# A change to a kernel

A Trainium2 kernel in raw Bass. Each change is traced through the code before it is run; then its result is given, and at the end why.

## The inputs

From the reference program:

~~~python
kernel_name = 'mk_lm_tower_d1_tok_ids4096_r4_9bf0c8'
~~~

The reference program's inputs, by name, type and shape:

~~~text
x: int32 [4, 512]
L0_tok_A: float32 [16, 50257]
L0_tok_B: float32 [1024, 16]
L0_attn_Wqk_w: float32 [256, 1024]
L0_attn_Wqk_b: float32 [256]
L0_attn_Wv_w: float32 [128, 1024]
L0_attn_Wv_b: float32 [128]
L0_attn_Wo_w: float32 [1024, 128]
L0_attn_Wo_b: float32 [1024]
L0_ffn_gate_q: int32 [3584, 1024]
L0_ffn_gate_s: float32 [3584, 8]
L0_ffn_up_q: int32 [3584, 1024]
L0_ffn_up_s: float32 [3584, 8]
L0_ffn_down_q: int32 [1024, 3584]
L0_ffn_down_s: float32 [1024, 28]
~~~

## The kernel

This version passes the check below. Parts that the changes do not touch are left out, as marked.

~~~python
from contextlib import ExitStack
import concourse.bass as bass
from concourse import mybir
ALU = mybir.AluOpType
ACT = mybir.ActivationFunctionType
AX = mybir.AxisListType
F32 = mybir.dt.float32
F16 = mybir.dt.float16
BF16 = mybir.dt.bfloat16
I32 = mybir.dt.int32
P = 128
def lm_tower_kernel(nc, ids, A_T, B_T, wqkv_T, qkv_b, wo_T, wo_b, gu_q, gu_s, dn_q, dn_s, out):
    NT = ids.shape[1]
    R, D = B_T.shape
    HD = wo_T.shape[0]
    H = 8
    E = HD // H
    KD = D // P
    NB = 4
    TB = NT // NB
    S = TB * P
    IT = gu_q.shape[0]
    NBLK = gu_s.shape[0]
    HALF = D // 2
    EPS = 1e-5
    TERMS = 6
    KS = TERMS * E
    KX = KS + 3
    KM = KS + 2
    HG = 4
    VC = 32
    XS = 1024.0
    ctx = ExitStack()
    with ctx:
        def sb(name, shape, dt):
            return ctx.enter_context(nc.sbuf_tensor(name, shape, dt))
        def sem(name):
            return ctx.enter_context(nc.semaphore(name))
# ... lines 39 to 51 left out
        gs = hres[:, NT - 1, D // 2:D // 2 + 2 * IT * KD].rearrange("p (t m k) -> p t m k", t=IT, m=2)
        acc = hres[:, :, :].rearrange("p a c -> p (a c)").rearrange("p (h t) -> p h t", h=KD)
        oT = sb("oT", [P, 2, P], F32)
        identf = sb("identf", [P, P], F32)
        identb = sb("identb", [P, P], BF16)
# ... lines 57 to 69 left out
        nparts = sb("nparts", [P, 2, 2, TB], BF16)
# ... lines 71 to 74 left out
        smax = sb("smax", [P, 4], F32)
        smaxT = sb("smaxT", [2, P], F32)
        M = sb("M", [R, R], F32)
# ... lines 78 to 82 left out
        BT = flat[0:R, 3072:4096]
        BcT = flat[0:R, 4096:5120]
        Bs = hres[:, NT - 1, 0:D // 2].bitcast(BF16)
        MC = 3 * HD
        Ms = sums[:, 768:768 + MC // 2].bitcast(BF16)
        lowTs = sums[:, D:2 * D].bitcast(BF16)
# ... lines 89 to 92 left out
        def res(n):
            return hres[:, 9, S:2 * S] if n == 0 else hres[:, 4, 0:S]
# ... lines 95 to 97 left out
        woT = zflat[:, 0:D]
        lowTs0 = zflat[:, D:2 * D].bitcast(BF16)
        lstack = hres[:, NT - 2, 0:NT * KX // 2].bitcast(BF16).rearrange("p (n c) -> p n c", n=NT)
# ... lines 101 to 124 left out
        ds_ld = hres[0:IT, NT - 14, :]
        qkd = nc.dram_tensor("qkd", (NB, 2, 3, P, S), BF16, kind="Internal").ap()
        hkeep = nc.dram_tensor("hkeep", (NT * P, D), F32, kind="Internal").ap()
        xwords = xT[:, 0:2].rearrange("p b k j s -> p (b k j s)").bitcast(F32)
        def stages(n):
            return sums[:, 5 * D:5 * D + S] if n % 2 else tz[:, 0, :]
        def htile(t):
            if t < 5:
                return flat[:, (3 + t) * D:(4 + t) * D]
            if t < TB * 2:
                return sums[:, (t - 4) * D:(t - 3) * D]
            return xwords[:, (t - 2 * TB) * D:(t - 2 * TB + 1) * D]
        banks = ctx.enter_context(nc.psum_tensor("banks", [P, 8, 512], F32))
        def bank(i, n=1):
            return banks[:, i, :] if n == 1 else banks[:, i:i + n, :]
        def bankb(i):
            return banks[:, i, :].bitcast(BF16)
        ids_in = sem("ids_in")
# ... lines 143 to 145 left out
        wo_in = sem("wo_in")
        bo_in = sem("bo_in")
        sall_in = sem("sall_in")
# ... lines 149 to 168 left out
        smax_made = sem("smax_made")
# ... lines 170 to 180 left out
        lstackT_ps = sem("lstackT_ps")
        lowTs_made = sem("lowTs_made")
# ... lines 183 to 198 left out
        nparts_made = sem("nparts_made")
        maxrow_ps = sem("maxrow_ps")
        maxrow_made = sem("maxrow_made")
# ... lines 202 to 207 left out
        o_made = sem("o_made")
# ... lines 209 to 219 left out
        dsT_ps = sem("dsT_ps")
# ... lines 221 to 242 left out
        def tiles(slot, lag):
            for s in range(NT + lag):
                slot(s, s, 0)
        def tile_live(r, lag):
            return lag <= r < NT + lag
        NU = NB * H
        NG = NU // HG
        PV_LAG = 6
        OUT_LAG = PV_LAG + HG
        def heads(slot):
            for u in range(NU + OUT_LAG):
                slot(u)
        def exps(u):
            return (exa, exb)[u // HG % 2][:, u % HG]
        def live(u, lag):
            return lag <= u < NU + lag
        def group_out(u):
            return u >= OUT_LAG and (u - OUT_LAG) % HG == 0
        CELLS = 2 * IT
        HEAD, BODY, TURNS = 4, 4, 12
        HALVES = 2 * KD
        DRING = 4
        def schedule(eng, slot):
            for s in range(HEAD):
                slot(s, s, s // 2)
            with eng.Fori(0, TURNS) as i:
                for r in range(HEAD, HEAD + BODY):
                    slot(i * BODY + r, r, i * 2 + r // 2)
            for s in range(HEAD + TURNS * BODY, CELLS + 2):
                slot(s, s, s // 2)
        def has_cell(r):
            return 0 <= r < CELLS
        def gap_down(r, q):
            c = r - 2 if q < KD else r - 1
            if not has_cell(c):
                return None
            return c, (q + KD if q < KD else q - KD)
        def tail_tile(x):
            return x // 16 * 8 + x % 8, x // 8 % 2
        def tail_of(r, q):
            return (r - CELLS) * 16 + q
        def dve_tile(x):
            if x < 16:
                return x % 4 == 3
            return x % 2 == 1 or x >= 28
        def dve_tiles(x):
            return sum(dve_tile(y) for y in range(x))
        def load_stack(eng, i, h0, h1, signal):
            b, x = i // 2, i % 2
            eng.wait_ge(qk_out[i % 2], 16 * (b + 1))
            dst = (qT, kT)[x][:, b * H + h0:b * H + h1, :]
            for r, j in enumerate(((0, 0, 0, 1, 1, 2), (0, 1, 2, 0, 1, 0))[x]):
                eng.dma_start(dst[r * E:(r + 1) * E], qkd[b, x, j].rearrange("(h e) s -> e h s", h=H)[:, h0:h1, :])\
                    .then_inc(signal, 16)
        block = ctx.enter_context(nc.Block())
        def stand(eng):
            eng.sem_inc(waited, 1)
        @block.sync
        def _(sp):
            sp.dma_start(ids_sb[:, :], ids).then_inc(ids_in, 16)
            sp.dma_start(BT, B_T).then_inc(BT_in, 16)
            sp.dma_start(wqkv, wqkv_T.rearrange("(k p) n -> p k n", p=P)).then_inc(wqkv_in, 16)
            sp.dma_start(brow[:, 0, 0:3 * HD], qkv_b).then_inc(bias_in, 16)
            sp.dma_start(hres[:, NT - 1, D // 2:D // 2 + 2 * IT * KD].rearrange("p (b c) -> p b c", b=NBLK),
                         gu_s.rearrange("b p c -> p b c")).then_inc(sall_in, 16)
            sp.dma_start(ds_ld, dn_s).then_inc(sall_in, 16)
            sp.dma_start(bo[:, 0, :], wo_b.partition_broadcast(1)).then_inc(bo_in, 16)
            sp.dma_start(woT, wo_T).then_inc(wo_in, 16)
            sp.wait_ge(chain, 4)
            for g, j in enumerate((0, 1, 2, 0, 1, 0)):
                sp.dma_start(Bs[g * R:(g + 1) * R, :], Bparts[:, j, :]).then_inc(Bs_in, 16)
            sp.wait_ge(ones2_set, 1)
            sp.dma_start(kT[KS:KM, :, :], ones2[:, :].unsqueeze(1).broadcast_to([2, NU, S])).then_inc(ones_in, 16)
            sp.wait_ge(chain, 8)
            for j in range(3):
                sp.dma_start(Ms[KS + j:KS + j + 1, :], bparts[:, j, :]).then_inc(Ms_in, 16)
            def store_parts(i):
                if i < 2:
                    sp.wait_ge(part30_made, i + 1)
                else:
                    sp.wait_ge(part3_made, i - 1)
                sp.dma_start(qkd[i // 2, i % 2].rearrange("j p s -> p j s"), part[:, i % 2, :, :])\
                    .then_inc(qk_out[i % 2], 16)
            store_parts(0)
            store_parts(1)
            load_stack(sp, 0, 0, 4, qk_in[0])
            for i in range(2):
                load_stack(sp, i, 4, 8, qk_in0b)
            store_parts(2)
# ... lines 332 to 334 left out
            for b in range(2, NB):
                for i in range(2 * b, 2 * b + 2):
                    store_parts(i)
                if b == 2:
                    sp.wait_ge(boparts_made, 1)
                    for j in range(3):
                        sp.dma_start(Bs[KS + j:KS + j + 1, :], boparts[:, j, :]).then_inc(Bsb_in, 16)
                for i in range(2 * b, 2 * b + 2):
                    load_stack(sp, i, 0, H, qk_in[b])
            def load(n, odd, src):
                if not isinstance(n, int) or n >= 2:
                    sp.wait_ge(cast_made, n - 1)
                    stand(sp)
                sp.dma_start(qst[:, odd, :], src).then_inc(q_in[odd], 16)
            def load_tile(i, a):
                load(i * 3 + 2, a, dn_q[i])
                load(i * 3 + 3, 1 - a, gu_q[i + 1, 0])
                load(i * 3 + 4, a, gu_q[i + 1, 1])
            load(0, 0, gu_q[0, 0])
            load(1, 1, gu_q[0, 1])
            for t in range(NT):
                sp.wait_ge(h_made, t + 1)
                sp.dma_start(hkeep[t * P:(t + 1) * P, :], hres[:, t, :]).then_inc(hkeep_out, 16)
            with sp.Fori(0, IT // 2 - 1) as i:
                for a in range(2):
                    load_tile(i * 2 + a, a)
            load_tile(IT - 2, 0)
            load(3 * IT - 1, 1, dn_q[IT - 1])
            sp.wait_ge(hkeep_out, 16 * NT)
            for t in range(2 * TB):
# ... lines 365 to 379 left out
        def _(pool):
            pool.memset(identf[:, :], 0.0).then_inc(ident_step, 1)
            pool.memset(identb[:, :], 0.0).then_inc(ident_step, 1)
            pool.wait_ge(ident_step, 2)
            for m in (identf, identb):
                pool.affine_select(out=m[:, :], in_=m[:, :], compare_op=ALU.not_equal, fill=1.0, base=0,
                                   pattern=[[-1, P]], channel_multiplier=1).then_inc(ident_step, 1)
            pool.memset(mhalf[:, :], -0.5).then_inc(mhalf_set, 1)
            pool.wait_ge(mhalf_set, 1)
            def gather(t0, t1):
                for t in range(t0, t1):
                    pool.indirect_dma_start(out=low[:, t, :], out_offset=None, in_=A_T,
                                            in_offset=bass.IndirectOffsetOnAxis(ap=ids_sb[:, t:t + 1], axis=0))\
                        .then_inc(low_in[t // TB], 16)
            def rstd1(b):
                pool.wait_ge(var1_made, b + 1)
                v = rs1[:, b * TB:b * TB + TB]
                pool.tensor_tensor(v, v, mhalf[:, b * TB:b * TB + TB], ALU.pow).then_inc(rstd1_made, 1)
            def low_part(i):
                pool.wait_ge(part2_made, i + 1)
                pool.tensor_tensor(part[:, i % 2, 2, :], res(i % 2), part[:, i % 2, 1, :],
                                   ALU.subtract).then_inc(part3_made, 1)
            pool.wait_ge(ids_in, 16)
            gather(0, 8)
            rstd1(0)
            gather(8, NT)
            rstd1(1)
            rstd1(2)
            low_part(2)
            low_part(3)
            rstd1(3)
            pool.wait_ge(Bs_in, 16 * TERMS)
            vc = vx.rearrange("p t b h c -> p (t b h) c")
            pool.memset(vc[:, :, E:E + 1], 1.0).then_inc(vx_ones, 1)
            pool.memset(vc[:, :, E + 1:VC], 0.0).then_inc(vx_ones, 1)
            def head_slot(u):
                if live(u, 1):
                    m, np_ = nmax[:, (u - 1) % 2, :], nparts[:, (u - 1) % 2]
                    pool.wait_ge(max_made, u * 2)
                    if u >= 3:
                        pool.wait_ge(maxrow_ps, u - 2)
                    pool.tensor_copy(np_[:, 0, :], m).then_inc(nparts_made, 1)
                    pool.wait_ge(nparts_made, 2 * u - 1)
                    pool.tensor_tensor(np_[:, 1, :], m, np_[:, 0, :], ALU.subtract).then_inc(nparts_made, 1)
                if 1 <= u <= 6 and (u - 1) % 3 < 2:
                    low_part(4 + (u - 1) // 3 * 2 + (u - 1) % 3)
            heads(head_slot)
            def cast(n, odd, dst):
                pool.wait_ge(q_in[odd], (n // 2 if isinstance(n, int) else n[0]) * 16 + 16)
                stand(pool)
                pool.tensor_copy(dst, qst[:, odd, :]).then_inc(cast_made, 1)
            def set_scales(i, a):
                stand(pool)
                pool.tensor_copy(cur[:, a, :], tab[:, i, :] if isinstance(i, int) else
                                 tab[:, bass.ds(i, 1), :].rearrange("p a c -> p (a c)")).then_inc(cur_set, 1)
            def slot(s, r, i):
# ... lines 436 to 449 left out
                if r % 2 == 0:
# ... lines 451 to 453 left out
                    if r < CELLS - 2:
                        if r >= 2:
                            pool.wait_ge(gate_ps, s * HALVES)
                        cast(i * 3 + 3 if isinstance(i, int) else ((i - a) // 2 * 3 + 1 + (3 * a + 1) // 2,), 1 - a,
                             wgu[:, 1 - a, 0, :])
                elif r < CELLS - 2:
                    if r >= 2:
                        pool.wait_ge(up_ps, (s - 1) * HALVES)
# ... lines 462 to 493 left out
                pool.wait_ge(stage_made, n + 1)
                pool.tensor_tensor(hv, hv, stages(n), ALU.add).then_inc(pool_out, 1)
        @block.scalar
        def _(act):
            act.wait_ge(BcT_ps, 1)
            act.activation(Bc[:, :, :, :], bank(6)[:, 0:KD * R].rearrange("p (k e) -> p k e", k=KD).unsqueeze(2)
                           .broadcast_to([P, KD, TERMS, R]), ACT.Copy).then_inc(Bc_made, 1)
            def copy_lowT(b):
                act.wait_ge(lowT_ps, b + 1)
                if b >= 2:
                    act.wait_ge(y_ps, b - 1)
                act.activation(lowT[:, b % 2, :], bank(4 + b % 2)[0:R], ACT.Copy).then_inc(lowT_made, 1)
            def copy_stack(n, dst, c0, c, k):
                act.wait_ge(lstackT_ps, n + 1)
                act.activation(dst[0:KX, c0:c0 + c], bankb(k)[0:KX, 0:c], ACT.Copy).then_inc(lowTs_made, 1)
            def high(i, k):
                act.wait_ge(qkv_ps, i // 2 * 3 + i % 2 + 1)
                if i >= 2:
                    act.wait_ge(qk_out[i % 2], 16 * (i // 2))
                act.activation(part[:, i % 2, 0, :], bank(k), ACT.Copy).then_inc(part1_made, 1)
            def mid(i):
                act.wait_ge(res1_made, i + 1)
                act.activation(part[:, i % 2, 1, :], res(i % 2), ACT.Copy).then_inc(part2_made, 1)
            copy_lowT(0)
            copy_lowT(1)
            copy_stack(0, lowTs, 0, S, 6)
            high(0, 2)
            high(1, 7)
            mid(0)
            mid(1)
            copy_lowT(2)
            load_stack(act, 1, 0, 4, qk_in[0])
            copy_stack(1, lowTs, S, S, 6)
            high(2, 2)
            high(3, 7)
            mid(2)
            mid(3)
            copy_lowT(3)
            copy_stack(2, lowTs, 2 * S, S, 6)
            copy_stack(3, lowTs, 3 * S, S, 6)
            def head_slot(u):
                if group_out(u):
                    g = (u - OUT_LAG) // HG
                    act.wait_ge(pv_ps, g + 1)
                    if g:
                        act.wait_ge(oq_ps, g)
                    act.activation(oraw[:, :], bank(7), ACT.Copy).then_inc(oraw_made, 1)
                if live(u, 2) and u >= 2 + 2 * HG:
                    act.wait_ge(pv_ps, (u - 2 - 2 * HG) // HG + 1)
                if u == 6:
                    act.wait_ge(boparts_made, 1)
                    act.wait_ge(Ms_in, 48)
                    act.wait_ge(ones_in, 16)
                elif u == 8:
                    act.wait_ge(part3_made, 2 * NB - 2)
                elif u == 9:
                    act.wait_ge(Bsb_in, 48)
                if 1 <= u <= 6 and (u - 1) % 3 < 2:
                    mid(4 + (u - 1) // 3 * 2 + (u - 1) % 3)
                for k in range(TB):
                    if live(u, 2):
                        act.wait_ge(scoreT_ps, (u - 2) * TB + k + 1)
                        act.activation(exps(u - 2)[:, k, :], bank(4 + k % 2), ACT.Exp).then_inc(ex_made, 1)
                    if k == 1 and live(u, 1):
                        act.wait_ge(maxrow_ps, u)
                        act.activation(qT[KS:KM, u - 1, :], bank(6)[KS:KM, :], ACT.Copy).then_inc(maxrow_made, 1)
                if u < 6 and u % 3 < 2:
                    high(4 + u // 3 * 2 + u % 3, 7)
                if u == 0:
                    act.wait_ge(dsT_ps, 1)
                    act.wait_ge(spow_step, 9)
                    act.activation(tab[:, :, 2 * KD:3 * KD].rearrange("p t h -> p h t"),
                                   bank(5)[:, 0:KD * IT].rearrange("p (h t) -> p h t", h=KD), ACT.Copy,
                                   scale=spow[:, 7:8].bitcast(F32)).then_inc(dtab_made, 1)
                    copy_stack(4, lowTs0, 0, 2 * S, 4)
                elif u == 1:
                    copy_stack(5, lowTs0, 2 * S, 2 * S, 5)
            heads(head_slot)
            def slot(s, r, i):
                a = r // 2 % 2
                if has_cell(r):
# ... lines 575 to 577 left out
                    for k in range(KD - 1):
                        act.wait_ge(gate_ps, s * HALVES + 2 * k + 2)
                        act.activation(bank(0, 2), bank(0, 2), ACT.Copy, scale=cur[:, a, k:k + 1])\
                            .then_inc(gate_scaled, 1)
                        act.wait_ge(up_ps, s * HALVES + 2 * k + 2)
                        act.activation(bank(2, 2), bank(2, 2), ACT.Copy, scale=cur[:, a, KD + k:KD + k + 1])\
                            .then_inc(up_scaled, 1)
                    for h in range(2):
# ... lines 586 to 590 left out
            def norm_slot(s, r, i):
                if tile_live(r, 0):
                    if r >= 2:
                        act.wait_ge(wo_ps, s - 1)
                    act.wait_ge(oT_ps, s + 1)
                    act.activation(oT[:, r % 2, :], bank(r % 2)[:, 0:HD], ACT.Copy).then_inc(oT_made, 1)
                if tile_live(r, 3):
                    t, b = (r - 3) % TB, i + (r - 3) // TB
                    for j in range(2):
                        act.wait_ge(xsT_ps, s * 2 - 5 + j)
                        act.activation(xT[:, b, 4 * j:4 * j + 4, 0, t * P:(t + 1) * P],
                                       bank(6 + j).rearrange("p (k s) -> p k s", k=4),
                                       ACT.Copy).then_inc(xhi_made, 1)
                if tile_live(r, 1):
                    act.wait_ge(st2_made, s)
                    stand(act)
                    act.activation(hres[:, i * TB + (r - 1), :].rearrange("p (a c) -> p a c", a=2),
                                   bank(2 + 2 * ((r - 1) % 2), 2), ACT.Copy).then_inc(h_made, 1)
            tiles(norm_slot, 4)
            schedule(act, slot)
            for n, x in enumerate([x for x in range(2 * NT) if not dve_tile(x)]):
# ... lines 612 to 614 left out
                if n >= 2:
                    act.wait_ge(pool_out, n - 1)
                act.activation(stages(n), bank(x % 4), ACT.Copy).then_inc(stage_made, 1)
        @block.vector
        def _(dve):
            done = [0]
            def link(ins):
                done[0] += 1
                ins.then_inc(chain, 1)
                dve.wait_ge(chain, done[0])
            def fill(stack, parts):
                last = None
                for j, (a, c) in enumerate(((0, 3), (3, 5), (5, 6))):
                    last = dve.tensor_copy(stack[:, :, a:c, :],
                                           parts(j).unsqueeze(2).broadcast_to([P, stack.shape[1], c - a, E]))
                return last
            dve.wait_ge(ident_step, 4)
            dve.tensor_reduce(gmask[:, :], identf[:, :].rearrange("p (g e) -> p g e", e=R), AX.X, ALU.add)\
                .then_inc(mask_step, 1)
            dve.wait_ge(mask_step, 1)
# ... lines 635 to 639 left out
            dve.wait_ge(BT_in, 16)
            dve.tensor_reduce(bmean[:, :], BT, AX.X, ALU.add).then_inc(Bc_step, 1)
            dve.wait_ge(Bc_step, 1)
            dve.tensor_scalar(bmean[:, :], bmean[:, :], 1.0 / D, None, ALU.mult).then_inc(Bc_step, 1)
# ... lines 644 to 647 left out
                                          op1=ALU.subtract))
            link(dve.tensor_copy(Bparts[:, 1, :], Bres))
            link(dve.tensor_tensor(Bparts[:, 2, :], Bres, Bparts[:, 1, :], ALU.subtract))
            dve.memset(ones2[:, :], 1.0).then_inc(ones2_set, 1)
            dve.wait_ge(bias_in, 16)
            link(dve.tensor_copy(bparts[:, 0, :], brow[:, 0, :]))
            link(dve.tensor_tensor(brow[:, 1, :], brow[:, 0, :], bparts[:, 0, :], ALU.subtract))
            link(dve.tensor_copy(bparts[:, 1, :], brow[:, 1, :]))
            link(dve.tensor_tensor(bparts[:, 2, :], brow[:, 1, :], bparts[:, 1, :], ALU.subtract))
            dve.wait_ge(M_ps, 1)
            dve.tensor_copy(M[:, :], bank(2)[0:R, 0:R]).then_inc(M_made, 1)
            dve.memset(lstack[:, :, KS:KX], 1.0).then_inc(lstack_ones, 1)
            def split_M():
                dve.wait_ge(qkv_M_ps, 1)
                dve.wait_ge(mask_step, 4)
                dve.tensor_copy(Mpart[:, 0, :], bank(7)[0:KS, 0:MC]).then_inc(Ms_step, 1)
                dve.wait_ge(Ms_step, 1)
                dve.scalar_tensor_tensor(out=Mres, in0=Mpart[:, 0, :], scalar=rmask[0:KS, 0:1],
                                         in1=bank(7)[0:KS, 0:MC], op0=ALU.mult, op1=ALU.add).then_inc(Ms_step, 1)
                dve.wait_ge(Ms_step, 2)
                dve.tensor_copy(Mpart[:, 1, :], Mres).then_inc(Ms_step, 1)
                dve.wait_ge(Ms_step, 3)
                dve.scalar_tensor_tensor(out=Ms[0:KS, :], in0=Mpart[:, 1, :], scalar=rmask[0:KS, 1:2], in1=Mres,
                                         op0=ALU.mult, op1=ALU.add).then_inc(Ms_step, 1)
            def low_stack(src, t0, n):
                lv = lstack[:, t0:t0 + n, 0:KS].rearrange("p n (r e) -> p n r e", r=TERMS)
                lp, lr = lpart[:, :, t0:t0 + n, :], lres[:, t0:t0 + n, :]
                link(dve.tensor_copy(lp[:, 0], src[:, t0:t0 + n, :]))
                link(dve.tensor_tensor(lr, src[:, t0:t0 + n, :], lp[:, 0], ALU.subtract))
                link(dve.tensor_copy(lp[:, 1], lr))
                for a, c, j in ((0, 3, 0), (3, 5, 1)):
                    dve.tensor_copy(lv[:, :, a:c, :], lp[:, j].unsqueeze(2).broadcast_to([P, n, c - a, R]))
                dve.tensor_tensor(lv[:, :, 5, :], lr, lp[:, 1], ALU.subtract).then_inc(lstack_made, 1)
            def var1(b):
                n0, v = b * TB, rs1[:, b * TB:b * TB + TB]
                dve.wait_ge(y_ps, b + 1)
                dve.wait_ge(low_in[b], 16 * TB)
                link(dve.tensor_tensor(yl[:, n0:n0 + TB, :], bank(min(b, 1))[:, n0 * R:(n0 + TB) * R]
                                       .rearrange("p (n r) -> p n r", n=TB), low[:, n0:n0 + TB, :], ALU.mult))
                link(dve.tensor_reduce(v, yl[:, n0:n0 + TB, :], AX.X, ALU.add))
                link(dve.tensor_scalar(v, v, 0.0, 4.0 / D, ALU.max, ALU.mult))
                dve.tensor_scalar(v, v, EPS, None, ALU.add).then_inc(var1_made, 1)
            def scaled_stack(b):
                n0 = b * TB
                dve.wait_ge(rstd1_made, b + 1)
                link(dve.scalar_tensor_tensor(out=lowx[:, n0:n0 + TB, :], in0=low[:, n0:n0 + TB, :], scalar=2.0,
                                              in1=rs1[:, n0:n0 + TB].unsqueeze(2).broadcast_to([P, TB, R]),
                                              op0=ALU.mult, op1=ALU.mult))
                low_stack(lowx[:, :, :], n0, TB)
            def low_part(i):
                dve.wait_ge(part2_made, i + 1)
                dve.tensor_tensor(part[:, i % 2, 2, :], res(i % 2), part[:, i % 2, 1, :],
                                  ALU.subtract).then_inc(part30_made, 1)
            def residue(i, k):
                if i >= 4:
                    dve.wait_ge(part3_made, i - 3)
                dve.wait_ge(part1_made, i + 1)
                dve.tensor_tensor(res(i % 2), bank(k), part[:, i % 2, 0, :], ALU.subtract).then_inc(res1_made, 1)
            def values(b, k):
                if b == 0:
                    dve.wait_ge(Bs_in, 16 * TERMS)
                dve.wait_ge(qkv_ps, b * 3 + 3)
                dve.tensor_scalar(vx[:, :, b, :, 0:E], bank(k).rearrange("p (t h e) -> p t h e", t=TB, h=H),
                                  float(HD) ** -0.5, None, ALU.mult).then_inc(v_made, 1)
            var1(0)
            dve.wait_ge(sall_in, 32)
            dve.memset(smax[:, :], 0.0).then_inc(smax_made, 1)
            dve.wait_ge(smax_made, 1)
            for m in range(2):
                x = dve.tensor_reduce(smax[:, m:m + 1], gs[:, :, m, :], AX.XY, ALU.max, apply_absolute_value=True)
            x.then_inc(smax_made, 1)
            scaled_stack(0)
            split_M()
            residue(0, 2)
            residue(1, 7)
            low_part(0)
            low_part(1)
            values(0, 0)
            var1(1)
            dve.wait_ge(smaxT_ps, 1)
            dve.reduce_max(smax[0:2, 2:3], bank(3)[0:2, 256:256 + P], AX.X).then_inc(smaxT_step, 1)
            dve.wait_ge(smaxT_step, 1)
            dve.tensor_copy(smaxT[:, :], smax[0:2, 2:3].broadcast_to([2, P])).then_inc(smaxT_step, 1)
            scaled_stack(1)
            var1(2)
# ... lines 733 to 735 left out
            dve.wait_ge(spow_step, 1)
            dve.tensor_scalar(sexp[:, 0:2], sexp[:, 0:2], 64, None, ALU.max).then_inc(spow_step, 1)
            dve.wait_ge(spow_step, 2)
            dve.tensor_tensor(sexp[:, 6:7], sexp[:, 0:1], sexp[:, 1:2], ALU.add).then_inc(spow_step, 1)
            dve.wait_ge(spow_step, 3)
            dve.tensor_scalar(sexp[:, 7:8], sexp[:, 6:7], -114, 1, ALU.add, ALU.max).then_inc(spow_step, 1)
            dve.tensor_scalar(sexp[:, 5:6], sexp[:, 6:7], -1, 347, ALU.mult, ALU.add).then_inc(spow_step, 1)
            dve.wait_ge(spow_step, 5)
            dve.tensor_scalar(sexp[:, 7:8], sexp[:, 7:8], 254, None, ALU.min).then_inc(spow_step, 1)
            dve.tensor_scalar(sexp[:, 5:6], sexp[:, 5:6], 1, 254, ALU.max, ALU.min).then_inc(spow_step, 1)
            dve.wait_ge(spow_step, 7)
            dve.tensor_single_scalar(spow[:, 5:6], sexp[:, 5:6], 23, ALU.logical_shift_left).then_inc(spow_step, 1)
# ... lines 748 to 754 left out
            def bo_parts(n):
                if n == 0:
                    dve.wait_ge(bo_in, 16)
                    dve.wait_ge(Ms_in, 48)
                    link(dve.tensor_copy(boparts[:, 0, :], bo[:, 0, :]))
                elif n == 1:
                    link(dve.tensor_tensor(bo[:, 1, :], bo[:, 0, :], boparts[:, 0, :], ALU.subtract))
                elif n == 2:
                    link(dve.tensor_copy(boparts[:, 1, :], bo[:, 1, :]))
                else:
                    dve.tensor_tensor(boparts[:, 2, :], bo[:, 1, :], boparts[:, 1, :], ALU.subtract)\
                        .then_inc(boparts_made, 1)
            def scale_table(n):
                gk = gs[:, :, :, :].rearrange("p t m k -> p (t m) k")
                tv = tab[:, :, 0:2 * KD].rearrange("p t (m k) -> p t m k", m=2)
                low_ = rfloor.unsqueeze(2).broadcast_to([P, 2 * IT, KD])
                if n:
                    dve.wait_ge(tab_step, n)
                if n == 0:
                    x = dve.tensor_reduce(rfloor, gk, AX.X, ALU.max, apply_absolute_value=True)
                elif n == 1:
                    x = dve.tensor_scalar(rfloor, rfloor, 2.0 ** -40, 2.0 ** -100, ALU.mult, ALU.max)
# ... lines 777 to 796 left out
            def head_slot(u):
                if 8 <= u < 18:
                    scale_table(u - 8)
                if group_out(u - 1):
                    g = (u - 1 - OUT_LAG) // HG
                    oq = bank(6).rearrange("p (t j c) -> p t j c", t=TB, j=HG)
                    c0 = g * HG * E
                    ov = o_sb.rearrange("p t b c -> p t (b c)")[:, :, c0:c0 + HG * E]
                    dve.wait_ge(oq_ps, g + 1)
                    dve.reciprocal(rden[:, :, :], oq[:, :, :, E]).then_inc(rden_made, 1)
                    dve.wait_ge(rden_made, g + 1)
                    dve.tensor_tensor(ov.rearrange("p t (j e) -> p t j e", j=HG), oq[:, :, :, 0:E],
                                      rden[:, :, :].unsqueeze(3).broadcast_to([P, TB, HG, E]), ALU.mult)\
                        .then_inc(o_made, 1)
                for a in range(2):
                    if live(u, 0):
                        if a == 0 and u >= 2:
                            dve.wait_ge(nparts_made, 2 * (u - 1))
                        dve.wait_ge(score_ps, u * 2 + a + 1)
                        dve.reduce_max(nmax[:, u % 2, 2 * a:2 * a + 2], bank(2 * a, 2), AX.X, negate=True)\
                            .then_inc(max_made, 1)
                if u < 2:
                    dve.wait_ge(lstackT_ps, 2 * u + 2)
                    low_stack(low[:, :, :], u * 2 * TB, 2 * TB)
                if u < 4:
                    bo_parts(u)
                if u < 6:
                    if u % 3 < 2:
                        residue(4 + u // 3 * 2 + u % 3, 7)
                    else:
                        values(2 + u // 3, 7)
            heads(head_slot)
            def norm_slot(s, r, i):
                def low_part(j):
                    if tile_live(r, 3):
                        t, b = (r - 3) % TB, i + (r - 3) // TB
                        dve.wait_ge(xhi_made, s * 2 - 5 + j)
                        xd = xT[:, b, 4 * j:4 * j + 4, :, t * P:(t + 1) * P]
                        dve.tensor_tensor(xd[:, :, 1, :], bank(6 + j)
                                          .rearrange("p (k s) -> p k s", k=4), xd[:, :, 0, :], ALU.subtract)\
                            .then_inc(xlo_made, 1)
# ... lines 838 to 854 left out
                if tile_live(r, 1):
                    dve.wait_ge(dve_step, s)
                    dve.tensor_scalar(nmean2[:, t:t + 1], mv1[:, t, 0:1], -1.0, None, ALU.mult)
                    dve.tensor_scalar(rs2[:, t:t + 1], mv1[:, t, 1:2], XS ** -2, EPS * XS ** -2, ALU.mult, ALU.add)\
                        .then_inc(var2_made, 1)
            dve.wait_ge(o_made, NG)
            tiles(norm_slot, 4)
            dve.wait_ge(hkeep_out, 16 * NT)
            dve.wait_ge(cur_set, 1)
            def down_add(s, r, q):
                c, x = gap_down(r, q)
                h, blk, a = x // 2, x % 2, c // 2 % 2
                ps = bank(4 + q % DRING)
                av = acc[:, h, (c % 2 * 2 + blk) * S:(c % 2 * 2 + blk + 1) * S]
                sc = cur[:, a, 2 * KD + h:2 * KD + h + 1]
                dve.wait_ge(down_ps, (s - r + c) * HALVES + x + 1)
                if c < 2:
                    dve.tensor_scalar(av, ps, sc, None, ALU.mult).then_inc(down_added, 1)
                else:
                    dve.scalar_tensor_tensor(out=av, in0=ps, scalar=sc, in1=av, op0=ALU.mult, op1=ALU.add)\
                        .then_inc(down_added, 1)
# ... lines 876 to 903 left out
            def out_add(x):
                if dve_tile(x):
                    if dve_tiles(x) == 0:
                        dve.wait_ge(hkeep_in, 16 * NT)
                    t, j = tail_tile(x)
                    hv = htile(t)[:, j * S:(j + 1) * S]
                    dve.wait_ge(outT_ps, x + 1)
                    dve.tensor_tensor(hv, bank(x % 4), hv, ALU.add).then_inc(dve_out, 1)
            schedule(dve, slot)
            for x in range(24, 32):
                out_add(x)
        @block.tensor
        def _(pe):
            pe.wait_ge(ident_step, 4)
            pe.wait_ge(Bc_step, 3)
            for k in range(KD):
                i = pe.transpose(bank(6)[:, k * R:(k + 1) * R], BcT[:, k * P:(k + 1) * P], identf[0:R, 0:R])
            i.then_inc(BcT_ps, 1)
            pe.wait_ge(Bc_made, 1)
            def transpose_low(b):
                pe.wait_ge(low_in[b], 16 * TB)
                if b >= 2:
                    pe.wait_ge(lowT_made, b - 1)
                for n in range(TB):
                    i = pe.transpose(bank(4 + b % 2)[0:R, n * P:(n + 1) * P], low[:, b * TB + n, :], identf[:, :])
                i.then_inc(lowT_ps, 1)
            def gram(b):
                pe.wait_ge(lowT_made, b + 1)
                if b >= 2:
                    pe.wait_ge(var1_made, b)
                for n in range(TB):
                    c = (b * TB + n) * R
                    i = pe.matmul(bank(min(b, 1))[:, c:c + R], lowT[:, b % 2, n * P:(n + 1) * P], M[:, :],
                                  start=True, stop=True)
                i.then_inc(y_ps, 1)
            def transpose_stack(n, t0, nt, k):
                pe.wait_ge(lstack_made, n + 1)
                for t in range(nt):
                    i = pe.transpose(bankb(k)[0:KX, t * P:(t + 1) * P], lstack[:, t0 + t, :], identb[:, :])
                i.then_inc(lstackT_ps, 1)
            for k in range(KD):
                i = pe.matmul(bank(2)[0:R, 0:R], Bc[:, k, 0, :], Bc[:, k, 0, :], start=(k == 0), stop=(k == KD - 1))
            i.then_inc(M_ps, 1)
            transpose_low(0)
            pe.wait_ge(wqkv_in, 16)
            for k in range(KD):
                if k == KD // 2:
                    pe.wait_ge(M_made, 1)
                    gram(0)
                i = pe.matmul(bank(7)[0:KS, 0:MC], Bc[:, k, :, :], wqkv[:, k, :], start=(k == 0), stop=(k == KD - 1))
            i.then_inc(qkv_M_ps, 1)
            def project(b, m, k):
                x = lowTs[0:KX, b * S:(b + 1) * S]
                if m < 2:
                    pe.matmul(bank(k), Ms[0:KX, m * HD:(m + 1) * HD], x, start=True, stop=True).then_inc(qkv_ps, 1)
                else:
                    for t in range(TB):
                        i = pe.matmul(bank(k)[:, t * HD:(t + 1) * HD], x[:, t * P:(t + 1) * P],
                                      Ms[0:KX, 2 * HD:3 * HD], start=True, stop=True)
                    i.then_inc(qkv_ps, 1)
            transpose_low(1)
            pe.wait_ge(lstack_ones, 1)
            transpose_stack(0, 0, TB, 6)
            gram(1)
            pe.wait_ge(lowTs_made, 1)
            pe.wait_ge(Ms_in, 48)
            pe.wait_ge(Ms_step, 4)
            project(0, 0, 2)
            project(0, 1, 7)
            project(0, 2, 0)
            pe.wait_ge(smax_made, 2)
            pe.transpose(bank(3)[0:2, 256:256 + P], smax[:, 0:2], identf[:, :]).then_inc(smaxT_ps, 1)
            transpose_low(2)
            gram(2)
            pe.wait_ge(smaxT_step, 2)
            pe.matmul(bank(3)[:, 256 + P:258 + P], smaxT[:, :], identf[0:2, 0:2], start=True, stop=True)\
                .then_inc(sall_ps, 1)
            transpose_stack(1, TB, TB, 6)
            pe.wait_ge(lowTs_made, 2)
            pe.wait_ge(res1_made, 1)
            project(1, 0, 2)
            pe.wait_ge(res1_made, 2)
            project(1, 1, 7)
            pe.wait_ge(v_made, 1)
            project(1, 2, 0)
            transpose_low(3)
            gram(3)
            transpose_stack(2, 2 * TB, TB, 6)
            pe.wait_ge(lowT_made, 4)
            pe.wait_ge(sall_in, 32)
            for k in range(KD):
                i = pe.transpose(bank(5)[:, k * IT:(k + 1) * IT], ds_ld[:, k * P:(k + 1) * P], identf[0:IT, 0:IT])
            i.then_inc(dsT_ps, 1)
            pe.wait_ge(lowTs_made, 3)
            transpose_stack(3, 3 * TB, TB, 6)
            pe.wait_ge(lowTs_made, 4)
            pe.wait_ge(spow_step, 1)
            pe.wait_ge(v_made, 2)
            pe.wait_ge(res1_made, 4)
            pe.wait_ge(ones_in, 16)
            def head_slot(u):
                def scores(a):
                    if live(u, 0):
                        if u:
                            pe.wait_ge(max_made, u * 2 + a - 1)
                        for t in (2 * a, 2 * a + 1):
                            x = pe.matmul(bank(t), qT[0:KS, u, t * P:(t + 1) * P], kT[0:KS, u, :],
                                          start=True, stop=True)
                        x.then_inc(score_ps, 1)
                def scores_t(k):
                    if live(u, 2):
                        if u == 2 and k < 2:
                            pe.wait_ge(lowTs_made, 5 + k)
                        if k == 0:
                            pe.wait_ge(maxrow_made, u - 1)
                        if u >= 3 or k >= 2:
                            pe.wait_ge(ex_made, (u - 2) * TB + k - 1)
                        pe.matmul(bank(4 + k % 2), kT[0:KM, u - 2, k * P:(k + 1) * P],
                                  qT[0:KM, u - 2, :], start=True, stop=True).then_inc(scoreT_ps, 1)
                if u < NU and u % H == 0:
                    pe.wait_ge(qk_in[u // H], 16 * 2 * TERMS)
                if u == 4:
                    pe.wait_ge(qk_in0b, 16 * 2 * TERMS)
                scores_t(0)
                scores(0)
                scores_t(1)
                if live(u, PV_LAG):
                    g, k = (u - PV_LAG) // HG, (u - PV_LAG) % HG
                    pe.wait_ge(ex_made, TB * (HG * (g + 1) - 1) + k + 1)
                    if k == 0 and g:
                        pe.wait_ge(oraw_made, g)
                    elif k == 0:
                        pe.wait_ge(v_made, NB)
                    for j in range(HG):
                        x = pe.matmul(bank(7)[VC * j:VC * (j + 1), :], vheads[:, k, g * HG + j, :],
                                      exps(g * HG + j)[:, k, :], start=(k == 0), stop=(k == TB - 1))
                    if k == TB - 1:
                        x.then_inc(pv_ps, 1)
                if live(u, 1):
                    pe.wait_ge(nparts_made, u * 2)
                    if u >= 2:
                        pe.wait_ge(maxrow_made, u - 1)
                    if u > OUT_LAG:
                        pe.wait_ge(o_made, (u - OUT_LAG - 1) // HG + 1)
                    for t in range(TB):
                        x = pe.matmul(bank(6)[KS:KM, t * P:(t + 1) * P], nparts[:, (u - 1) % 2, :, t],
                                      identb[:, :], start=True, stop=True)
                    x.then_inc(maxrow_ps, 1)
                scores_t(2)
                scores(1)
                scores_t(3)
                if u < 6:
                    if u:
                        pe.wait_ge(res1_made, 4 + (u // 3) * 2 + min(u % 3, 2))
                        pe.wait_ge(v_made, 2 + u // 3)
                    project(2 + u // 3, u % 3, 7)
                if u == 0:
                    transpose_stack(4, 0, 2 * TB, 4)
                elif u == 1:
                    pe.wait_ge(dtab_made, 1)
                    transpose_stack(5, 2 * TB, 2 * TB, 5)
                if group_out(u):
                    g = (u - OUT_LAG) // HG
                    pe.wait_ge(oraw_made, g + 1)
                    if g:
                        pe.wait_ge(o_made, g)
                    pe.wait_ge(maxrow_made, min(u, NU))
                    for t in range(TB):
                        x = pe.transpose(bank(6)[:, t * P:(t + 1) * P], oraw[:, t * P:(t + 1) * P], identf[:, :])
                    x.then_inc(oq_ps, 1)
            pe.wait_ge(vx_ones, 2)
            heads(head_slot)
            def norm_slot(s, r, i):
                if tile_live(r, 1):
# ... lines 1078 to 1082 left out
                    for j in range(2):
                        pe.matmul(bank(2 + 2 * p + j), lowTs0[0:KX, ns], Bs[0:KX, j * 512:(j + 1) * 512],
                                  start=True, stop=False)
                        x = pe.matmul(bank(2 + 2 * p + j), oT[:, p, :], woT[:, j * 512:(j + 1) * 512],
                                      start=False, stop=True)
                    x.then_inc(wo_ps, 1)
                if tile_live(r, 0):
                    pe.wait_ge(ocur_made, s + 1)
                    pe.transpose(bank(r % 2)[:, 0:HD], o_cur[:, r % 2, :], identf[:, :]).then_inc(oT_ps, 1)
                if tile_live(r, 3):
                    p = (r - 3) % 2
                    pe.wait_ge(xs_made, s - 2)
                    for j in range(2):
                        if r >= 4:
                            pe.wait_ge(xlo_made, s * 2 - 7 + j)
                        for k in range(4):
                            x = pe.transpose(bank(6 + j)[:, k * P:(k + 1) * P],
                                             xs[:, p, (4 * j + k) * P:(4 * j + k + 1) * P], identf[:, :])
                        x.then_inc(xsT_ps, 1)
            pe.wait_ge(wo_in, 16)
            pe.wait_ge(ex_made, NU * TB)
            pe.wait_ge(Bs_in, 16 * TERMS)
# ... lines 1105 to 1139 left out
                def group(k, m, made, scaled, used):
                    w = wgu[:, a, m, k * P:(k + 1) * P]
                    if k == 0 and p == 0:
                        pe.wait_ge(cast_made, i * 3 + 1 + m)
                    for h in range(2):
                        if k == 0 and r >= 1:
                            pe.wait_ge(used, s * 2 - 1 + h)
                        if k and h == 0:
                            pe.wait_ge(scaled, s * (KD - 1) + k)
                        pe.matmul(bank(2 * m + h), w, xT[:, 2 * p + h, k, 0, :], start=(k == 0), stop=False, skip_group_check=k > 0)
                        pe.matmul(bank(2 * m + h), w, xT[:, 2 * p + h, k, 1, :], start=False, stop=True, skip_group_check=k > 0)\
                            .then_inc(made, 1)
# ... lines 1152 to 1163 left out
def kernel(x, L0_tok_A, L0_tok_B, L0_attn_Wqk_w, L0_attn_Wqk_b, L0_attn_Wv_w, L0_attn_Wv_b, L0_attn_Wo_w,
# ... lines 1165 to 1168 left out
    def arr(a):
        return np.asarray(a)
    nb, seq = x.shape
    D = L0_tok_B.shape[0]
    HD = L0_attn_Wv_w.shape[0]
# ... lines 1174 to 1177 left out
    def up_tiles(w):
        i, d = w.shape
        return arr(w).reshape(i // P, P, d // P, P).transpose(0, 3, 2, 1).reshape(i // P, P, d)
    def up_scales(s):
        i, g = s.shape
        return arr(s).reshape(i // (2 * P), 2, P, g).transpose(0, 2, 1, 3)
# ... lines 1184 to 1199 left out
    args = [nc.dram_tensor(k, v.shape, mybir.dt.from_np(v.dtype), kind="ExternalInput").ap()
            for k, v in arrays.items()]
    out = nc.dram_tensor("out", (nb * seq, D), F32, kind="ExternalOutput").ap()
# ... lines 1203 to 1206 left out
~~~

## The check

Each version is built for the chip and then run in the instruction-level simulator with its race detector on. The run must end, and the outputs must be finite and agree with the reference within bounds. A version can fail by a data race, a semaphore race, a deadlock, NaN or inf, wrong values, a read of memory that it has not written, or a refusal by the build. The simulator fills memory that was never written with NaN and refuses most reads of bytes that still belong to an earlier tile.

## Change 1, to the kernel above

~~~diff
--- before.py
+++ after.py
@@ -307,7 +307,6 @@
                          gu_s.rearrange("b p c -> p b c")).then_inc(sall_in, 16)
             sp.dma_start(ds_ld, dn_s).then_inc(sall_in, 16)
             sp.dma_start(bo[:, 0, :], wo_b.partition_broadcast(1)).then_inc(bo_in, 16)
-            sp.dma_start(woT, wo_T).then_inc(wo_in, 16)
             sp.wait_ge(chain, 4)
             for g, j in enumerate((0, 1, 2, 0, 1, 0)):
                 sp.dma_start(Bs[g * R:(g + 1) * R, :], Bparts[:, j, :]).then_inc(Bs_in, 16)
@@ -316,6 +315,7 @@
             sp.wait_ge(chain, 8)
             for j in range(3):
                 sp.dma_start(Ms[KS + j:KS + j + 1, :], bparts[:, j, :]).then_inc(Ms_in, 16)
+            sp.dma_start(woT, wo_T).then_inc(wo_in, 16)
             def store_parts(i):
                 if i < 2:
                     sp.wait_ge(part30_made, i + 1)
@@ -402,8 +402,9 @@
             pool.wait_ge(ids_in, 16)
             gather(0, 8)
             rstd1(0)
-            gather(8, NT)
+            gather(8, 15)
             rstd1(1)
+            gather(15, NT)
             rstd1(2)
             low_part(2)
             low_part(3)
@@ -529,8 +530,6 @@
             mid(2)
             mid(3)
             copy_lowT(3)
-            copy_stack(2, lowTs, 2 * S, S, 6)
-            copy_stack(3, lowTs, 3 * S, S, 6)
             def head_slot(u):
                 if group_out(u):
                     g = (u - OUT_LAG) // HG
@@ -557,6 +556,8 @@
                     if k == 1 and live(u, 1):
                         act.wait_ge(maxrow_ps, u)
                         act.activation(qT[KS:KM, u - 1, :], bank(6)[KS:KM, :], ACT.Copy).then_inc(maxrow_made, 1)
+                if u == 0:
+                    copy_stack(3, lowTs, 2 * S, 2 * S, 6)
                 if u < 6 and u % 3 < 2:
                     high(4 + u // 3 * 2 + u % 3, 7)
                 if u == 0:
@@ -657,6 +658,12 @@
             dve.wait_ge(M_ps, 1)
             dve.tensor_copy(M[:, :], bank(2)[0:R, 0:R]).then_inc(M_made, 1)
             dve.memset(lstack[:, :, KS:KX], 1.0).then_inc(lstack_ones, 1)
+            dve.wait_ge(sall_in, 32)
+            dve.memset(smax[:, :], 0.0).then_inc(smax_made, 1)
+            dve.wait_ge(smax_made, 1)
+            for m in range(2):
+                x = dve.tensor_reduce(smax[:, m:m + 1], gs[:, :, m, :], AX.XY, ALU.max, apply_absolute_value=True)
+            x.then_inc(smax_made, 1)
             def split_M():
                 dve.wait_ge(qkv_M_ps, 1)
                 dve.wait_ge(mask_step, 4)
@@ -710,12 +717,6 @@
                 dve.tensor_scalar(vx[:, :, b, :, 0:E], bank(k).rearrange("p (t h e) -> p t h e", t=TB, h=H),
                                   float(HD) ** -0.5, None, ALU.mult).then_inc(v_made, 1)
             var1(0)
-            dve.wait_ge(sall_in, 32)
-            dve.memset(smax[:, :], 0.0).then_inc(smax_made, 1)
-            dve.wait_ge(smax_made, 1)
-            for m in range(2):
-                x = dve.tensor_reduce(smax[:, m:m + 1], gs[:, :, m, :], AX.XY, ALU.max, apply_absolute_value=True)
-            x.then_inc(smax_made, 1)
             scaled_stack(0)
             split_M()
             residue(0, 2)
@@ -915,10 +916,15 @@
         @block.tensor
         def _(pe):
             pe.wait_ge(ident_step, 4)
+            def warm(n):
+                for _ in range(n):
+                    pe.matmul(bank(0)[:, 0:P], identb[:, :], identb[:, :], start=True, stop=True)
+            warm(36)
             pe.wait_ge(Bc_step, 3)
             for k in range(KD):
                 i = pe.transpose(bank(6)[:, k * R:(k + 1) * R], BcT[:, k * P:(k + 1) * P], identf[0:R, 0:R])
             i.then_inc(BcT_ps, 1)
+            warm(16)
             pe.wait_ge(Bc_made, 1)
             def transpose_low(b):
                 pe.wait_ge(low_in[b], 16 * TB)
@@ -936,18 +942,20 @@
                     i = pe.matmul(bank(min(b, 1))[:, c:c + R], lowT[:, b % 2, n * P:(n + 1) * P], M[:, :],
                                   start=True, stop=True)
                 i.then_inc(y_ps, 1)
-            def transpose_stack(n, t0, nt, k):
+            def transpose_stack(n, t0, nt, k, c0=0):
                 pe.wait_ge(lstack_made, n + 1)
                 for t in range(nt):
-                    i = pe.transpose(bankb(k)[0:KX, t * P:(t + 1) * P], lstack[:, t0 + t, :], identb[:, :])
+                    i = pe.transpose(bankb(k)[0:KX, c0 + t * P:c0 + (t + 1) * P], lstack[:, t0 + t, :], identb[:, :])
                 i.then_inc(lstackT_ps, 1)
             for k in range(KD):
                 i = pe.matmul(bank(2)[0:R, 0:R], Bc[:, k, 0, :], Bc[:, k, 0, :], start=(k == 0), stop=(k == KD - 1))
             i.then_inc(M_ps, 1)
-            transpose_low(0)
+            warm(12)
             pe.wait_ge(wqkv_in, 16)
             for k in range(KD):
-                if k == KD // 2:
+                if k == 3:
+                    transpose_low(0)
+                elif k == 6:
                     pe.wait_ge(M_made, 1)
                     gram(0)
                 i = pe.matmul(bank(7)[0:KS, 0:MC], Bc[:, k, :, :], wqkv[:, k, :], start=(k == 0), stop=(k == KD - 1))
@@ -988,15 +996,7 @@
             project(1, 2, 0)
             transpose_low(3)
             gram(3)
-            transpose_stack(2, 2 * TB, TB, 6)
             pe.wait_ge(lowT_made, 4)
-            pe.wait_ge(sall_in, 32)
-            for k in range(KD):
-                i = pe.transpose(bank(5)[:, k * IT:(k + 1) * IT], ds_ld[:, k * P:(k + 1) * P], identf[0:IT, 0:IT])
-            i.then_inc(dsT_ps, 1)
-            pe.wait_ge(lowTs_made, 3)
-            transpose_stack(3, 3 * TB, TB, 6)
-            pe.wait_ge(lowTs_made, 4)
             pe.wait_ge(spow_step, 1)
             pe.wait_ge(v_made, 2)
             pe.wait_ge(res1_made, 4)
@@ -1013,7 +1013,7 @@
                 def scores_t(k):
                     if live(u, 2):
                         if u == 2 and k < 2:
-                            pe.wait_ge(lowTs_made, 5 + k)
+                            pe.wait_ge(lowTs_made, 4 + k)
                         if k == 0:
                             pe.wait_ge(maxrow_made, u - 1)
                         if u >= 3 or k >= 2:
@@ -1027,6 +1027,21 @@
                 scores_t(0)
                 scores(0)
                 scores_t(1)
+                if live(u, 1):
+                    pe.wait_ge(nparts_made, u * 2)
+                    if u == 1:
+                        pe.wait_ge(lowTs_made, 3)
+                    if u >= 2:
+                        pe.wait_ge(maxrow_made, u - 1)
+                    if u > OUT_LAG:
+                        pe.wait_ge(o_made, (u - OUT_LAG - 1) // HG + 1)
+                    for t in range(TB):
+                        x = pe.matmul(bank(6)[KS:KM, t * P:(t + 1) * P], nparts[:, (u - 1) % 2, :, t],
+                                      identb[:, :], start=True, stop=True)
+                    x.then_inc(maxrow_ps, 1)
+                scores_t(2)
+                scores(1)
+                scores_t(3)
                 if live(u, PV_LAG):
                     g, k = (u - PV_LAG) // HG, (u - PV_LAG) % HG
                     pe.wait_ge(ex_made, TB * (HG * (g + 1) - 1) + k + 1)
@@ -1039,27 +1054,23 @@
                                       exps(g * HG + j)[:, k, :], start=(k == 0), stop=(k == TB - 1))
                     if k == TB - 1:
                         x.then_inc(pv_ps, 1)
-                if live(u, 1):
-                    pe.wait_ge(nparts_made, u * 2)
-                    if u >= 2:
-                        pe.wait_ge(maxrow_made, u - 1)
-                    if u > OUT_LAG:
-                        pe.wait_ge(o_made, (u - OUT_LAG - 1) // HG + 1)
-                    for t in range(TB):
-                        x = pe.matmul(bank(6)[KS:KM, t * P:(t + 1) * P], nparts[:, (u - 1) % 2, :, t],
-                                      identb[:, :], start=True, stop=True)
-                    x.then_inc(maxrow_ps, 1)
-                scores_t(2)
-                scores(1)
-                scores_t(3)
+                if u == 0:
+                    pe.wait_ge(lowTs_made, 2)
+                    transpose_stack(2, 2 * TB, TB, 6, 0)
+                    transpose_stack(3, 3 * TB, TB, 6, S)
+                    pe.wait_ge(sall_in, 32)
+                    for k in range(KD):
+                        i = pe.transpose(bank(5)[:, k * IT:(k + 1) * IT], ds_ld[:, k * P:(k + 1) * P],
+                                         identf[0:IT, 0:IT])
+                    i.then_inc(dsT_ps, 1)
+                    transpose_stack(4, 0, 2 * TB, 4)
+                    pe.wait_ge(lowTs_made, 3)
                 if u < 6:
                     if u:
                         pe.wait_ge(res1_made, 4 + (u // 3) * 2 + min(u % 3, 2))
                         pe.wait_ge(v_made, 2 + u // 3)
                     project(2 + u // 3, u % 3, 7)
-                if u == 0:
-                    transpose_stack(4, 0, 2 * TB, 4)
-                elif u == 1:
+                if u == 1:
                     pe.wait_ge(dtab_made, 1)
                     transpose_stack(5, 2 * TB, 2 * TB, 5)
                 if group_out(u):
~~~

### Trace

1. The hunks in order.
- sync: the `woT` load (`wo_in`) moves behind `sp.wait_ge(chain, 8)` and the `Ms` loads.
- gpsimd: `gather(8, NT)` becomes `gather(8, 15)`, `rstd1(1)`, `gather(15, NT)`; it touches `low`, `low_in[3]`.
- scalar: `copy_stack(2, ...)` and `copy_stack(3, ...)` before the heads become one `copy_stack(3, lowTs, 2 * S, 2 * S, 6)` in head slot 0.
- vector: the `smax` block moves in front of `var1(0)`.
- tensor: `warm` matmuls on bank 0; `transpose_low(0)` moves inside the `wqkv` loop, at k = 3, and `gram(0)` moves there from k = KD // 2 to k = 6; `transpose_stack` gains `c0`.
- tensor: stacks 2 and 3 and the `ds_ld` transposes leave the section before the heads and enter head slot 0, after the scores; the waits `lowTs_made` 3 and 4 leave too, and slot 0 has `lowTs_made` 2 and 3.
- tensor: `scores_t` waits `4 + k`; the PV matmuls move behind `scores_t(3)`.

2. Sizes. A bank is 512 fp32 and `project` writes S columns, so S=512, TB=4, NT=16. D=1024, HD=128, E=R=16, KS=96, KX=99, KM=98 fit the other slices.

3. Does the late `woT` load miss a reader? The tensor queue still has `pe.wait_ge(wo_in, 16)` before the norm slots. `chain` 8 comes from the vector queue's early links, none of which needs `woT`. Closed.

4. Can the late gather of tile 15 lock anything? `rstd1(1)` needs `var1(1)`, which needs `low_in[1]` (tiles 4 to 7) and `y_ps` 2. Tile 15 feeds only `low_in[3]`, awaited by `transpose_low(3)` and `var1(3)`. `low_in[3]` still totals 64. No cycle.

5. `smax` moved: its `sall_in` 32 comes from loads sync issues before its first wait. `smax_made` still reaches 1, then 2, before `pe.wait_ge(smax_made, 2)`. Closed.

6. `warm` reads `identb` after `ident_step` 4, when both selects are done. It writes bank 0 columns 0 to 127; the first reader of bank 0 is `var1(0)` after `y_ps` 1, and `gram(0)` follows on the same queue with `start=True`. The operands are bf16 in SBUF with a PSUM output, so they are legal. `transpose_low(0)` writes bank 4 inside the bank 7 group and leaves its bits alone.

7. Counts of `lowTs_made`: stack 0 gives 1, stack 1 gives 2, the merged copy 3, `copy_stack(4)` 4, `copy_stack(5)` 5. At u=2 the waits are 4 for bank 4 and 5 for bank 5, which match. `lstackT_ps` still runs 1 to 6, and the merged copy waits for 4, so both halves are present. 1024 bf16 columns are 2 KiB, one bank.

8. Bank 6: stacks 2 and 3 land at columns 0 to 511 and 512 to 1023. The Trainium skill's PSUM page says such transposes overwrite, never accumulate, so a shared bank is sound. `pe.wait_ge(lowTs_made, 2)` covers the former content, and `lowTs_made` 3 precedes the maxrow matmuls at u=1.

9. Deadlock at u=0? PE issues the scores, then stacks 2 and 3. Vector reduces the scores, passes `lstackT_ps` 2, and writes `lstack` tiles 0 to 7, giving `lstack_made` 5 for stack 4. Scalar does the merged copy at `lstackT_ps` 4, so PE passes `lowTs_made` 3 and runs `project(2, 0, 7)`; then `high(4, 7)` passes `qkv_ps` 7. At u=1 vector waits `lstackT_ps` 4, already met. No cycle appears.

10. PV moved: at u=10 it waits `oraw_made` 1. Scalar makes that at the start of its slot 10 from `pv_ps` 1, raised at u=9. At u=11 maxrow waits `o_made` 1, from `oq_ps` 1 at the end of u=10. A middle trip, u=14, needs `pv_ps` 2 from u=13. At the last PV trip, u=37, g=7 and k=3 wait for `ex_made` 128, the final exp. All close.

11. Now the waits that left with the removed block. `transpose_stack(3, ...)` held `pe.wait_ge(lstack_made, 4)`, and `lowTs_made` 4 followed it. `lstack_made` 4 is raised by `scaled_stack(3)`, which needs `rstd1_made` 4, and so `var1_made` 4. It thereby ordered `var1(3)` before any score matmul. Does something else still do that?

12. What is at stake: `gram(3)` writes `bank(min(b, 1))`, that is bank 1, columns 192 to 255. `var1(3)` reads them with `dve.tensor_tensor(yl[...], bank(min(b, 1))[...], ...)` after `y_ps` 4. At u=0, `scores(0)` runs t in (0, 1) and `pe.matmul(bank(t), ...)` with t=1 overwrites all 512 columns of bank 1. At u=0 there is no `max_made` wait.

13. Waits left on PE between `gram(3)` and that write: `lowT_made` 4, `spow_step` 1, `v_made` 2, `res1_made` 4, `ones_in`, `qk_in[0]`.
- `lowT_made` 4 precedes `gram(3)` itself, so it cannot prove a later read.
- `spow_step` 1 comes from the left-out lines 733 to 735 at the latest; the printed `dve.wait_ge(spow_step, 1)` precedes the left-out section.
- `res1_made` 4: scalar runs `mid(3)`, which awaits it, before `copy_lowT(3)`, and `gram(3)` needs that copy. It therefore precedes `var1(3)`.
- `qk_in[0]` comes from parts 0 and 1 on sync and scalar; the scalar load stands before `copy_stack(1, ...)`. Neither depends on `var1(3)`.
- `ones_in` depends on `ones2_set`.

14. Only `v_made` 2 could help, if `values(1, 0)` stood after `var1(3)` on vector. Those calls are among the left-out lines 748 to 754, so their order is not seen. `values(1, 0)` needs only `qkv_ps` 6, raised before `transpose_low(3)`, so nothing printed places it after `var1(3)`. No printed line closes this edge.

15. The remaining possibility is plain timing: `gram(3)` and the scores can be separated by the arrival of `qk_in[0]`, yet that wait does not order `var1(3)` before the scores. The Trainium skill's PSUM page makes TensorE writing while VectorE reads one bank and quadrant a collision, whichever columns they touch. Bank 0 is safe, since `values(1, 0)` is its last reader and `v_made` 2 covers it.

16. `ds_ld` is read later than before. `sall_in` and `lowT_made` 4 still precede its transposes into bank 5, and stack 5 waits `dtab_made`. Its buffer's other users are partly left out.

17. Weighing: counts, merged copies and slot order close. The one open edge is bank 1 between `var1(3)` and the first score matmul, which lost its `lstack_made` 4 wait. It is met at u=0, before any other doubtful place. The likely result is a race report on PSUM; a pass would rest on the unseen order that makes `v_made` 2 follow `var1(3)`.

Verdict before the run: it fails with a data race (chance of passing: 42 in 100).

### Result

The version passed the check. It also gave the right result on a Trainium2 chip.

## Why change 1 passed

A near version failed with a data race:

~~~text
PsumBankConflict: PSUM bank conflict (core 0): Activation READ(banks) and the earlier PE WRITE(banks) both use PSUM bank 6, partitions 0-31, and nothing orders them: the earlier instruction is PE instruction #154 and engine Activation is only synchronized with PE instructions through #150.
Prior Instruction I-3860 :  PE Matmult out=[dt.bfloat16@banks_set+7040:[[8192, 99], [1, 128]]] in=[dt.bfloat16@identb_set:[[128, 128], [1, 128]], dt.bfloat16@hres_set+30157:[[32768, 128], [1, 99]]] start_tensor_calc=True stop_tensor_calc=True is_transpose=True tile_size=(128, 128) tile_position=(0, 0)  update:S[lstackT_ps]++1
[cut]
~~~

From that version to this one:

~~~diff
--- before.py
+++ after.py
@@ -505,7 +505,7 @@
                     act.wait_ge(y_ps, b - 1)
                 act.activation(lowT[:, b % 2, :], bank(4 + b % 2)[0:R], ACT.Copy).then_inc(lowT_made, 1)
-            def copy_stack(n, dst, c0, c, k, k0=0):
+            def copy_stack(n, dst, c0, c, k):
                 act.wait_ge(lstackT_ps, n + 1)
-                act.activation(dst[0:KX, c0:c0 + c], bankb(k)[0:KX, k0:k0 + c], ACT.Copy).then_inc(lowTs_made, 1)
+                act.activation(dst[0:KX, c0:c0 + c], bankb(k)[0:KX, 0:c], ACT.Copy).then_inc(lowTs_made, 1)
             def high(i, k):
                 act.wait_ge(qkv_ps, i // 2 * 3 + i % 2 + 1)
@@ -558,6 +558,5 @@
                         act.activation(qT[KS:KM, u - 1, :], bank(6)[KS:KM, :], ACT.Copy).then_inc(maxrow_made, 1)
                 if u == 0:
-                    copy_stack(2, lowTs, 2 * S, S, 6)
-                    copy_stack(3, lowTs, 3 * S, S, 6, S)
+                    copy_stack(3, lowTs, 2 * S, 2 * S, 6)
                 if u < 6 and u % 3 < 2:
                     high(4 + u // 3 * 2 + u % 3, 7)
@@ -1015,5 +1014,5 @@
                     if live(u, 2):
                         if u == 2 and k < 2:
-                            pe.wait_ge(lowTs_made, 5 + k)
+                            pe.wait_ge(lowTs_made, 4 + k)
                         if k == 0:
                             pe.wait_ge(maxrow_made, u - 1)
@@ -1032,5 +1031,5 @@
                     pe.wait_ge(nparts_made, u * 2)
                     if u == 1:
-                        pe.wait_ge(lowTs_made, 4)
+                        pe.wait_ge(lowTs_made, 3)
                     if u >= 2:
                         pe.wait_ge(maxrow_made, u - 1)
@@ -1066,5 +1065,5 @@
                     i.then_inc(dsT_ps, 1)
                     transpose_stack(4, 0, 2 * TB, 4)
-                    pe.wait_ge(lowTs_made, 4)
+                    pe.wait_ge(lowTs_made, 3)
                 if u < 6:
                     if u:
~~~

Bank 6 is where this change could most easily have broken. In slot 0 the tensor queue writes stack 2 at bf16 columns 0 to 511 and stack 3 at 512 to 1023, both in one 2 KiB bank, and ScalarE then evacuates it. The line that keeps this right is `copy_stack(3, lowTs, 2 * S, 2 * S, 6)`: its `act.wait_ge(lstackT_ps, n + 1)` asks for 4, so both stacks are finished before the read.

The near version split the copy. `copy_stack(2, lowTs, 2 * S, S, 6)` waited only for 3 and read bank 6 while stack 3 could still be writing it. The message fits: the output offset 7040 is bank 6 (6144) plus 896, the last of stack 3's four tiles. It is PE #154, with Activation synchronized only through #150, which is likely the last tile of stack 2. Different columns do not help. The deciding rule, in both the message and the Trainium skill's PSUM page, is that two engines must be ordered per bank and quadrant.

Afterwards `pe.wait_ge(lowTs_made, 3)` holds later bank 6 writes until the copy is done.

The bank 1 edge is closed in print. `pe.wait_ge(vx_ones, 2)` stands before `heads(head_slot)`, and gpsimd raises `vx_ones` only behind `rstd1(3)`, whose `pool.wait_ge(var1_made, b + 1)` asks for 4. So `var1(3)` has read bank 1 before the first score matmul. The passing run executes both accesses with the race detector on and reports nothing here.

The trace in hindsight. Steps 13, 14, 15 and 17 went wrong. Step 13's list of the waits left on PE omits `pe.wait_ge(vx_ones, 2)`. Step 14 found correctly that the printed lines do not place `values(1, 0)` against `var1(3)`, but its "Only `v_made` 2 could help" and "No printed line closes this edge" are false, so step 15's plain timing is not what remains. Step 17 then turned a closed edge into "The likely result is a race report on PSUM". That assumed the removed `lstack_made` 4 wait had been the only protection, although `vx_ones` 2 still carries `var1_made` 4 to the tensor queue through gpsimd. The passing version shows no such fault.

Step 7 reached the real risk, "the merged copy waits for 4, so both halves are present", yet treated it as a matter of data being there. Step 8 checked the users of bank 6 before and after the two stacks, but the two stacks only against each other. Neither asked whether ScalarE's read of bank 6 could meet a TensorE write to other columns, which `act.wait_ge(lstackT_ps, n + 1)` with n = 3 answers in print. The counts in steps 7, 9 and 10 hold.

To carry over. When two PSUM results are packed into one bank, check that the evacuating engine waits for the last write into that bank and quadrant, not just for the columns it reads, or that the later write waits for its read. When a removed wait seems to leave an edge open, list every remaining wait and follow each through the other queues; if the edge is still undecided, weigh it as undecided rather than as a race.
